# A change to a kernel

A Trainium2 kernel in raw Bass. Each change is traced through the code before it is run; then its result is given, and at the end why.

## The inputs

From the reference program:

~~~python
kernel_name = 'mk_hybrid_d1_jaxref_r8_67a14b'
~~~

The reference program's inputs, by name, type and shape:

~~~text
L0_attn_a_x: float32 [2, 2048, 128]
L0_attn_a_norm_w: float32 [128]
L0_attn_a_in_proj_w: float32 [772, 128]
L0_attn_a_conv_w: float32 [256, 4]
L0_attn_a_conv_b: float32 [256]
L0_attn_a_A_log: float32 [4]
L0_attn_a_D: float32 [4]
L0_attn_a_dt_bias: float32 [4]
L0_attn_a_out_proj_w: float32 [128, 256]
L0_attn_b_Wq: float32 [128, 128]
L0_attn_b_Wk: float32 [128, 128]
L0_attn_b_Wv: float32 [128, 128]
L0_attn_b_Wo: float32 [128, 128]
L0_ffn_norm_g: float32 [128]
L0_ffn_norm_b: float32 [128]
L0_ffn_slot_g: float32 [128]
L0_ffn_slot_b: float32 [128]
L0_ffn_scale: float32 [1]
L0_ffn_slot_embeds: float32 [16, 64, 128]
L0_ffn_Wg: float32 [16, 128, 256]
L0_ffn_bg: float32 [16, 256]
L0_ffn_Wu: float32 [16, 128, 256]
L0_ffn_bu: float32 [16, 256]
L0_ffn_Wd: float32 [16, 256, 128]
L0_ffn_bd: float32 [16, 128]
~~~

## The kernel

This version passes the check below. Parts that the changes do not touch are left out, as marked.

~~~python
import concourse.bass as bass
from concourse import mybir
from contextlib import ExitStack
F32 = mybir.dt.float32
F16 = mybir.dt.float16
ACT = mybir.ActivationFunctionType
ALU = mybir.AluOpType
AX = mybir.AxisListType
P = 128
BATCH, SEQ, DM = 2, 2048, 128
TILES = SEQ // P
NT = BATCH * TILES
LN_EPS, RMS_EPS, ATT_EPS = 1e-5, 1e-6, 1e-8
CH = 256
NH, HD = 4, 64
TAPS = 4
PROJ = 2 * CH + 2 * P
NE, SLOTS, FF = 16, 64, 256
NS = NE * SLOTS
EW = 3 * FF
SB = NS // P
AH, AD = 16, 8
AE = AD + 1
def wait(eng, sem, value):
    if isinstance(value, int) and value <= 0:
        return
    eng.wait_ge(sem, value)
# ... lines 28 to 30 left out
def periods(eng, plan, steps):
# ... lines 32 to 36 left out
    end = (steps - 2 - max(aheads)) // 2 + 1
    for i in range(-max(aheads), 4):
        body(0, i)
    with eng.Fori(2, end) as r:
        body(r, 0)
# ... lines 42 to 47 stand in the diff
    with ExitStack() as ctx:
        def sb(name, shape, dt=F32):
            return ctx.enter_context(nc.sbuf_tensor(name, shape, dt))
        def sem(name):
# ... lines 52 to 57 stand in the diff
        b_nat = sb("b_nat", [NE, 2, FF])
        bd_nat = sb("bd_nat", [NE, DM])
        se_st = sb("se_st", [P, SB, 6])
        se_half = sb("se_half", [P, 4, SB])
        se_v, se_sd, se_y, se_t = (sb(f"se_{w}", [P, 1, SB]) for w in ("v", "sd", "y", "t"))
        se_mean, se_scale = sb("se_mean", [P, SB]), sb("se_scale", [P, SB])
        cols = sb("cols", [P, 8])
        se32 = sb("se32", [P, NS])
        dskip = sb("dskip", [P, 2])
        tb = [ctx.enter_context(nc.psum_tensor(f"prep_ps{i}", [P, 512], F32)) for i in range(8)]
# ... lines 68 to 73 left out
        se_dve = sem("se_dve")
        se_root = sem("se_root")
        se_var = sem("se_var")
        se_scaled = sem("se_scaled")
        tr_done = sem("tr_done")
# ... lines 79 to 88 stand in the diff
            jobs.append((wa_nat[:, k, :], P, c.wqkvT[:, k * P:(k + 1) * P], "copy"))
        jobs.append((wa_nat[:, 3, :], P, c.waoT[:, :], "copy"))
        for which, dst in ((0, c.bgT), (1, c.buT)):
            for k in range(2):
                jobs.append((b_nat[:, which, k * P:(k + 1) * P], NE, dst[:, k, :], "copy"))
        jobs.append((bd_nat[:, :], NE, c.bdT[:, :], "copy"))
        for j in range(SB):
            jobs.append((se_nat[:, j, :], P, se32[:, j * P:(j + 1) * P], "slot"))
        first_se = len(jobs) - SB
        xf = c.x[:, :, :, :].rearrange("p b t d -> p (b t) d")
        block = ctx.enter_context(nc.Block(no_gpsimd_drain=True))
        @block.sync
        def _(sp):
            sp.dma_start(wp_nat[:, :, :], c.in_proj_w[0:PROJ, :].rearrange("(k p) d -> p k d", p=P)).then_inc(w_in, 16)
            sp.dma_start(wdt_nat[:, :], c.in_proj_w[PROJ:PROJ + NH, :]).then_inc(w_in, 16)
# ... lines 104 to 111 left out
            sp.dma_start(c.alog[:, :], c.A_log.rearrange("(a h) -> a h", a=1).broadcast_to([P, NH])).then_inc(cols_in, 16)
            sp.dma_start(c.dtb[:, :], c.dt_bias.rearrange("(a h) -> a h", a=1).broadcast_to([P, NH])).then_inc(cols_in, 16)
# ... lines 114 to 118 left out
        def _(act):
            act.dma_start(se_nat[:, :, :], c.slot_embeds.rearrange("e s d -> (e s) d")
                          .rearrange("(j p) d -> p j d", p=P)).then_inc(se_in, 16)
            for k, v in enumerate((c.norm_w, c.slot_g, c.slot_b)):
                act.dma_start(cols[:, k:k + 1], v.rearrange("(p a) -> p a", a=1)).then_inc(cols_in, 16)
            act.dma_start(cols[:, 3:4], c.scale.rearrange("(p a) -> p a", a=1).broadcast_to([P, 1])).then_inc(cols_in, 16)
# ... lines 125 to 130 left out
            for n, (src, rows, dst, how) in enumerate(jobs):
# ... lines 132 to 134 left out
                ps = tb[n % 8][:, 0:rows]
                if how == "norm":
                    nc.scalar.activation(dst, ps, ACT.Copy, scale=cols[:, 0:1]).then_inc(ev_act, 1)
                elif how == "slot":
                    nc.scalar.activation(dst, ps, ACT.Identity, scale=cols[:, 4:5], bias=cols[:, 5:6]).then_inc(ev_act, 1)
                elif how == "half":
                    nc.scalar.activation(dst, ps, ACT.Copy, scale=0.5).then_inc(ev_act, 1)
# ... lines 142 to 147 stand in the diff
            for b in range(BATCH):
                pool.dma_start(c.x[:, b, :, :], c.x_dram[b].rearrange("(t p) d -> p t d", p=P)).then_inc(x_in, 16)
            nc.gpsimd.memset(c.ident[:, :], 0.0).then_inc(masks_zero, 1)
            nc.gpsimd.memset(c.ones[:, :], 1.0).then_inc(masks_zero, 1)
            nc.gpsimd.memset(c.mask_blk[:, :, :], 1.0).then_inc(masks_zero, 1)
# ... lines 153 to 166 left out
            nc.gpsimd.tensor_tensor(c.sel[:, :], se32[:, :], c.seh[:, :], ALU.subtract).then_inc(se_lo, 1)
            pool.wait_ge(se_lo, 1)
        @block.vector
        def _(dve):
# ... lines 171 to 179 left out
            for j in range(SB):
                nc.vector.tensor_scalar(se_nat[:, j, :], se_nat[:, j, :], se_mean[:, j:j + 1], se_scale[:, j:j + 1],
                                        ALU.subtract, ALU.mult).then_inc(se_scaled, 1)
            dve.wait_ge(cols_in, 16 * 12)
            nc.vector.tensor_scalar(cols[:, 4:6], cols[:, 1:3], cols[:, 3:4], None, ALU.mult).then_inc(se_dve, 1)
            dve.wait_ge(se_dve, 9)
            nc.vector.tensor_scalar(c.dcol[:, :], dskip[:, :], 0.5, None, ALU.mult)
            dve.wait_ge(x_in, 16 * BATCH)
            with dve.Fori(0, NT // 8) as r:
# ... lines 189 to 194 stand in the diff
            pe.wait_ge(w_in, 16 * 10)
            for n, (src, rows, dst, how) in enumerate(jobs):
                if n >= 8:
                    m = n - 8
# ... lines 199 to 201 left out
                nc.tensor.transpose(tb[n % 8][:, 0:rows], src, c.ident[0:rows, 0:rows]).then_inc(tr_done, 1)
def variance(nc, dve, st, tmp, mean, sem, n):
    nc.vector.tensor_tensor(tmp[:, 0, :], st[:, :, 1], st[:, :, 4], ALU.add)
    nc.vector.tensor_tensor(tmp[:, 2, :], st[:, :, 2], st[:, :, 5], ALU.add)
    chain(dve, sem, nc.vector.tensor_tensor(tmp[:, 1, :], st[:, :, 1], st[:, :, 4], ALU.subtract), n + 1)
    nc.vector.tensor_scalar(mean, tmp[:, 0, :], 0.5, None, ALU.mult)
    chain(dve, sem, nc.vector.scalar_tensor_tensor(out=tmp[:, 1, :], in0=tmp[:, 1, :], scalar=0.25,
                                                   in1=tmp[:, 1, :], op0=ALU.mult, op1=ALU.mult), n + 2)
    chain(dve, sem, nc.vector.scalar_tensor_tensor(out=tmp[:, 3, :], in0=tmp[:, 2, :], scalar=1.0 / DM,
                                                   in1=tmp[:, 1, :], op0=ALU.mult, op1=ALU.add), n + 3)
def inverse_root(nc, dve, v, sd, y, t, outs, sem, n):
    chain(dve, sem, nc.vector.reciprocal(y, sd), n + 1)
    chain(dve, sem, nc.vector.tensor_tensor(t, y, y, ALU.mult), n + 2)
    chain(dve, sem, nc.vector.scalar_tensor_tensor(out=t, in0=t, scalar=-0.5, in1=v, op0=ALU.mult, op1=ALU.mult), n + 3)
    for out, k in outs:
        last = nc.vector.scalar_tensor_tensor(out=out, in0=t[:, k, :], scalar=1.5, in1=y[:, k, :],
                                              op0=ALU.add, op1=ALU.mult)
    return last
def row_scales(nc, c, name, norms):
    with ExitStack() as ctx:
        n = len(norms)
        half = ctx.enter_context(nc.sbuf_tensor(f"{name}_half", [P, 4, NT], F32))
        v, sd, y, t = (ctx.enter_context(nc.sbuf_tensor(f"{name}_{w}", [P, n, NT], F32)) for w in ("v", "sd", "y", "t"))
# ... lines 225 to 229 left out
        def _(dve):
            variance(nc, dve, c.st, half, c.mean[:, :], step, 0)
            for k, (out, a, b) in enumerate(norms):
                last = nc.vector.tensor_scalar(v[:, k, :], half[:, 3, :], a, b, ALU.mult, ALU.add)
# ... lines 234 to 241 left out
def moe_normalise(nc, c, name, xh, xT):
    with ExitStack() as ctx:
        def sem(what):
            return nc.alloc_semaphore(f"{name}_{what}")
        G = 4
        xn = ctx.enter_context(nc.sbuf_tensor(f"{name}_xn", [P, 2, G, DM], F32))
        xa = ctx.enter_context(nc.sbuf_tensor(f"{name}_xa", [P, 2, G * P], F32))
        ps = [ctx.enter_context(nc.psum_tensor(f"{name}_nps{i}", [P, G * P], F32)) for i in range(2)]
        xn_ready, xn_hi, xn_split = sem("xn_ready"), sem("xn_hi"), sem("xn_split")
        transposed, affine, xa_split = sem("transposed"), sem("affine"), sem("xa_split")
        xf = c.x[:, :, :, :].rearrange("p b t d -> p (b t) d")
        block = ctx.enter_context(nc.Block(no_gpsimd_drain=True))
        NG = NT // G
        @block.vector
        def _(dve):
            def normalise(g, pp):
                wait(dve, transposed, g - 1)
                wait(dve, xn_split, g - 1)
                for q in range(G):
                    t = bass.ds(g * G + q, 1)
                    last = nc.vector.tensor_scalar(xn[:, pp, q, :], xf[:, t, :], c.mean[:, t], c.s[:, t],
                                                   ALU.subtract, ALU.mult)
                last.then_inc(xn_ready, 1)
            def low(g, pp):
                dve.wait_ge(affine, g + 1)
                cols = bass.ds(g * (G * P), G * P)
                nc.vector.tensor_tensor(xT[:, 1, cols], xa[:, pp, :], xT[:, 0, cols], ALU.subtract).then_inc(xa_split, 1)
# ... lines 269 to 278 left out
        def _(pool):
            def low(g, pp):
                pool.wait_ge(xn_hi, g + 1)
                t = bass.ds(g * G, G)
                nc.gpsimd.tensor_tensor(xh[:, t, 1, :], xn[:, pp, :, :], xh[:, t, 0, :], ALU.subtract)\
                    .then_inc(xn_split, 1)
# ... lines 285 to 288 left out
            pool.wait_ge(xn_split, NG)
        @block.tensor
        def _(pe):
            def transpose(g, pp):
                pe.wait_ge(xn_ready, g + 1)
# ... lines 294 to 304 left out
        def _(act):
            def apply(g, pp):
                act.wait_ge(xn_ready, g + 1)
                nc.scalar.copy(xh[:, bass.ds(g * G, G), 0, :], xn[:, pp, :, :]).then_inc(xn_hi, 1)
# ... lines 309 to 320 left out
def moe_dispatch(nc, c, name, xh, xT, sT):
    with ExitStack() as ctx:
        def sem(what):
            return nc.alloc_semaphore(f"{name}_{what}")
        NK = SEQ // 512
# ... lines 326 to 338 left out
        SL = [ctx.enter_context(nc.psum_tensor(f"{name}_S{i}", [P, 512], F32)) for i in range(2)]
# ... lines 340 to 350 left out
        def _(pe):
            def logit(r, q, banks=range(NK)):
                i, j, b = step(r, q)
                jj = bass.ds(j * P, P)
                for k in banks:
                    wait(pe, exped, 4 * i - 3 + k)
                    cols = slice(b * SEQ + k * 512, b * SEQ + (k + 1) * 512)
# ... lines 358 to 361 left out
            def transpose(r, q, g):
# ... lines 363 to 365 left out
                for k in range(4):
                    col = (4 * g + k) * P
                    last = nc.tensor.transpose(TB[g % 2][:, k, :], e32[:, b, col:col + P], c.ident[:, :])
                last.then_inc(transposed, 1)
            def collect(r, q, g):
# ... lines 371 to 374 left out
                for k in range(4):
                    t = b * TILES + 4 * g + k
                    first, final = g == 0 and k == 0, g == NK - 1 and k == 3
# ... lines 378 to 416 left out
        def _(dve):
# ... lines 418 to 425 left out
            def low(r, q, g):
                i, j, b = step(r, q)
                dve.wait_ge(hi_ready, 4 * i + g + 1)
                nc.vector.tensor_tensor(el[:, g, :, :], TB[g % 2][:, :, :], eh[:, g, :, :], ALU.subtract)\
                    .then_inc(lo_ready, 1)
# ... lines 431 to 435 left out
            def normalise(r, q):
# ... lines 437 to 440 left out
                nc.vector.scalar_tensor_tensor(out=slots[:, b, :], in0=SL[b][:, 0:P], scalar=rs[:, b, 1:2],
                                               in1=part[:, :], op0=ALU.mult, op1=ALU.add).then_inc(slots_ready, 1)
# ... lines 443 to 464 left out
        def _(act):
# ... lines 466 to 473 left out
            def high(r, q, g):
                i, j, b = step(r, q)
                act.wait_ge(transposed, 4 * i + g + 1)
                wait(act, summed, 4 * i + g - 3)
                nc.scalar.copy(eh[:, g, :, :], TB[g % 2][:, :, :]).then_inc(hi_ready, 1)
            def affine(r, q):
# ... lines 480 to 482 left out
                ps = SL[b][:, 2 * P:3 * P]
                nc.scalar.activation(aff[:, b, :], ps, ACT.Identity, scale=c.gcol[:, 0:1], bias=c.bcol[:, 0:1])
                nc.scalar.activation(sT[:, bass.ds(j, 1), 0, b, :], ps, ACT.Identity,
                                     scale=c.gcol[:, 0:1], bias=c.bcol[:, 0:1]).then_inc(slots_out, 1)
            def body(r, q, first=False, final=False):
                def ahead(k):
                    if not final:
                        exponential(r, q + 1, k)
                high(r, q, 0)
                high(r, q, 1)
                ahead(0)
                ahead(1)
                high(r, q, 2)
                ahead(2)
                high(r, q, 3)
                if not first:
# ... lines 499 to 502 left out
            body(0, 0, first=True)
# ... lines 504 to 508 left out
            body(SB - 1, 1, final=True)
            affine(SB - 1, 1)
        @block.gpsimd
        def _(pool):
            def low(r, q):
                i, j, b = step(r, q)
                pool.wait_ge(slots_out, i + 1)
                nc.gpsimd.tensor_tensor(sT[:, bass.ds(j, 1), 1, b, :], aff[:, b, :].unsqueeze(1),
                                        sT[:, bass.ds(j, 1), 0, b, :], ALU.subtract).then_inc(slots_low, 1)
            with pool.Fori(0, SB) as r:
                low(r, 0)
                low(r, 1)
            pool.wait_ge(slots_low, STEPS)
def moe_experts(nc, c, name, sT, eo):
    with ExitStack() as ctx:
        def sem(what):
            return nc.alloc_semaphore(f"{name}_{what}")
        def sb(what, shape, dt=F32):
            return ctx.enter_context(nc.sbuf_tensor(f"{name}_{what}", shape, dt))
        def pb(what):
            return ctx.enter_context(nc.psum_tensor(f"{name}_{what}", [P, 512], F32))
        FB = FF // P
        gate, hid = sb("gate", [P, 2, 2, FB, P]), sb("hid", [P, 2, 2, FB, P])
        hh, hl = sb("hh", [P, 2, 2, FB, P], F16), sb("hl", [P, 2, 2, FB, P], F16)
        oT = sb("oT", [P, 2, BATCH, P])
        HB = [[pb(f"H{pj}{e2}").ap().rearrange("p (w k s) -> p w k s", w=2, k=FB) for e2 in range(2)]
              for pj in range(2)]
        DB = [pb(f"D{pj}").ap()[:, 0:2 * P].rearrange("p (e s) -> p e s", e=2) for pj in range(2)]
# ... lines 537 to 547 left out
                body(2 * r + 1, 1)
                body(2 * r + 2, 0)
            body(SB - 1, 1)
            body(SB, 0)
        def exists(j, ahead):
# ... lines 553 to 563 stand in the diff
                e = 2 * j + e2
                wait(pe, hid_ready, e - 3)
# ... lines 566 to 572 stand in the diff
                pe.wait_ge(hid_lo, e + 1)
# ... lines 574 to 580 stand in the diff
                pe.wait_ge(biased, j + 1)
                wait(pe, out_lo, j - 1)
                for b in range(BATCH):
                    last = nc.tensor.transpose(OB[pj][:, b, :], oT[:, pj, b, :], c.ident[:, :])
                last.then_inc(out_transposed, 1)
# ... lines 586 to 596 left out
        def _(act):
            def gelu(j, pj, e2):
                e = 2 * j + e2
                act.wait_ge(up_done, e + 1)
                wait(act, hid_ready, e - 3)
                for k in range(FB):
                    last = nc.scalar.activation(gate[:, pj, e2, k, :], HB[pj][e2][:, 0, k, :], ACT.Gelu,
                                                bias=c.bgT[:, k, bass.ds(e, 1)])
                last.then_inc(gate_ready, 1)
            def high(j, pj, e2):
                e = 2 * j + e2
                act.wait_ge(hid_ready, e + 1)
                wait(act, down_done, e - 3)
                nc.scalar.copy(hh[:, pj, e2, :, :], hid[:, pj, e2, :, :]).then_inc(hid_hi, 1)
            def out_high(j, pj):
                act.wait_ge(out_transposed, j + 1)
                nc.scalar.copy(eo[:, :, bass.ds(j, 1), 0, :], OB[pj][:, :, :]).then_inc(out_hi, 1)
            def body(j, pj):
# ... lines 615 to 619 left out
                if exists(j, 1):
                    high(j + 1, 1 - pj, 0)
                    high(j + 1, 1 - pj, 1)
            periods(act, body)
        @block.gpsimd
        def _(pool):
            def low(j, pj, e2):
                e = 2 * j + e2
                pool.wait_ge(hid_hi, e + 1)
                wait(pool, down_done, e - 3)
                nc.gpsimd.tensor_tensor(hl[:, pj, e2, :, :], hid[:, pj, e2, :, :], hh[:, pj, e2, :, :], ALU.subtract)\
                    .then_inc(hid_lo, 1)
            def body(j, pj):
                if exists(j, 1):
                    low(j + 1, 1 - pj, 0)
                    low(j + 1, 1 - pj, 1)
# ... lines 636 to 638 left out
        def _(dve):
            def hidden(j, pj, e2):
                e = 2 * j + e2
                dve.wait_ge(gate_ready, e + 1)
                wait(dve, hid_lo, e - 3)
                for k in range(FB):
                    last = nc.vector.scalar_tensor_tensor(out=hid[:, pj, e2, k, :], in0=HB[pj][e2][:, 1, k, :],
                                                          scalar=c.buT[:, k, bass.ds(e, 1)], in1=gate[:, pj, e2, k, :],
                                                          op0=ALU.add, op1=ALU.mult)
# ... lines 648 to 671 left out
def moe_combine(nc, c, name, xT, eo, store):
    with ExitStack() as ctx:
        def sem(what):
            return nc.alloc_semaphore(f"{name}_{what}")
        NK = NS // 512
# ... lines 677 to 694 left out
        def _(pe):
            def logit(r, q):
                i, t, b = step(r, q)
                wait(pe, exped, i - 1)
                tok = bass.ds(b * SEQ + t * P, P)
# ... lines 700 to 705 left out
            def transpose(r, q):
                i, t, b = step(r, q)
                pe.wait_ge(exped, i + 1)
                for g in range(2):
                    wait(pe, lo_ready, 2 * i + g - 1)
                    for k in range(4):
                        col = (4 * g + k) * P
# ... lines 713 to 727 left out
        def _(dve):
# ... lines 729 to 733 left out
            def low(g):
                def piece(r, q):
                    i, t, b = step(r, q)
                    dve.wait_ge(hi_ready, 2 * i + g + 1)
                    sl = slice(4 * g, 4 * g + 4)
                    nc.vector.tensor_tensor(el[:, b, sl, :], TB[g][:, :, :], eh[:, b, sl, :], ALU.subtract)\
                        .then_inc(lo_ready, 1)
                return piece
# ... lines 742 to 747 left out
            def add(r, q):
                i, t, b = step(r, q)
                dve.wait_ge(part_ready, i + 1)
                xt = c.x[:, b, bass.ds(t, 1), :]
                nc.vector.scalar_tensor_tensor(out=xt, in0=OB[b][:, 0:P], scalar=rs[:, b, 1:2], in1=xt,
                                               op0=ALU.mult, op1=ALU.add).then_inc(main_added, 1)
# ... lines 754 to 757 left out
            plan = ((peak, 1), (add, -2), (inverse, 0), (low(0), 0), (low(1), 0))
# ... lines 759 to 761 left out
            def add(r, q):
                i, t, b = step(r, q)
                pool.wait_ge(main_added, i + 1)
                xt = c.x[:, b, bass.ds(t, 1), :].rearrange("p a d -> p (a d)")
                nc.gpsimd.tensor_tensor(xt, xt, part[:, b, :], ALU.add).then_inc(x_ready, 1)
# ... lines 767 to 769 left out
        def _(act):
# ... lines 771 to 777 left out
            def high(g):
                def piece(r, q):
                    i, t, b = step(r, q)
                    act.wait_ge(transposed, 2 * i + g + 1)
                    wait(act, summed, i - 1)
                    nc.scalar.copy(eh[:, b, 4 * g:4 * g + 4, :], TB[g][:, :, :]).then_inc(hi_ready, 1)
                return piece
# ... lines 785 to 791 left out
            periods(act, ((partial, -2), (high(0), 0), (high(1), 0), (exponential, 1)), STEPS)
# ... lines 793 to 813 left out
def moe(nc, c, name, store=False):
    row_scales(nc, c, f"{name}_rows", [(c.s, 1 + LN_EPS, LN_EPS * LN_EPS)])
    with ExitStack() as ctx:
        xT = ctx.enter_context(nc.sbuf_tensor(f"{name}_xT", [P, 2, BATCH * SEQ], F16))
        sT = ctx.enter_context(nc.sbuf_tensor(f"{name}_sT", [P, SB, 2, BATCH, P], F16))
        eo = ctx.enter_context(nc.sbuf_tensor(f"{name}_eo", [P, BATCH, SB, 2, DM], F16))
        with ExitStack() as tokens:
            xh = tokens.enter_context(nc.sbuf_tensor(f"{name}_xh", [P, NT, 2, DM], F16))
            moe_normalise(nc, c, f"{name}_norm", xh, xT)
            moe_dispatch(nc, c, f"{name}_disp", xh, xT, sT)
        moe_experts(nc, c, f"{name}_exp", sT, eo)
        moe_combine(nc, c, f"{name}_comb", xT, eo, store)
def ssm_inputs(nc, c, name, xT, dt_half, a, ecum, etot):
    with ExitStack() as ctx:
        def sem(what):
            return nc.alloc_semaphore(f"{name}_{what}")
# ... lines 830 to 836 stand in the diff
        ps = [ctx.enter_context(nc.psum_tensor(f"{name}_ps{i}", [P, G * P], F32)) for i in range(2)]
# ... lines 838 to 844 stand in the diff
        dts = DT[:, 0:NT * NH].rearrange("p (t h) -> p t h", h=NH)
        block = ctx.enter_context(nc.Block(no_gpsimd_drain=True))
        @block.vector
        def _(dve):
            def normalise(g, pp):
                wait(dve, transposed, g - 1)
                for q in range(G):
                    t = bass.ds(g * G + q, 1)
# ... lines 853 to 882 stand in the diff
            nc.vector.scalar_tensor_tensor(out=neg[:, :, :], in0=raw[:, :, :], scalar=-1.0, in1=raw[:, :, :],
                                           op0=ALU.mult, op1=ALU.min).then_inc(neg_ready, 1)
            dve.wait_ge(act_step, 2)
            chain(dve, dve_step, nc.vector.tensor_scalar(up[:, :, :], ex[:, :, :], 1.0, None, ALU.add), 2)
            nc.vector.reciprocal(rc[:, :, :], up[:, :, :]).then_inc(neg_ready, 1)
            chain(dve, dve_step, nc.vector.tensor_scalar(neg[:, :, :], up[:, :, :], -1.0, None, ALU.add), 3)
            chain(dve, dve_step, nc.vector.tensor_tensor(ex[:, :, :], ex[:, :, :], neg[:, :, :], ALU.subtract), 4)
            chain(dve, dve_step, nc.vector.tensor_tensor(ex[:, :, :], ex[:, :, :], rc[:, :, :], ALU.mult), 5)
# ... lines 891 to 894 left out
            nc.vector.tensor_scalar(dt_half[:, :, :], raw[:, :, :], 0.5, None, ALU.mult)
            nc.vector.scalar_tensor_tensor(out=a[:, :, :], in0=raw[:, :, :], scalar=-1.0,
                                           in1=ea[:, :].unsqueeze(1).broadcast_to([P, NT, NH]),
                                           op0=ALU.mult, op1=ALU.mult).then_inc(a_ready, 1)
        @block.tensor
# ... lines 900 to 948 stand in the diff
            act.wait_ge(neg_ready, 2)
            nc.scalar.activation(lg[:, :, :], up[:, :, :], ACT.Ln).then_inc(act_step, 1)
            act.wait_ge(sums_done, 1)
            nc.scalar.activation(ecum[:, :, :].rearrange("p t h -> p (t h)"), CU[:, 0:P], ACT.Exp)
            nc.scalar.activation(etot[:, :, :].rearrange("p t h -> p (t h)"), CU[:, P:2 * P], ACT.Exp)
def ssm_scan(nc, c, name, xT, dt_half, a, ecum, etot):
    with ExitStack() as ctx:
        def sem(what):
            return nc.alloc_semaphore(f"{name}_{what}")
        def sb(what, shape):
            return ctx.enter_context(nc.sbuf_tensor(f"{name}_{what}", shape, F32))
# ... lines 960 to 965 left out
        am, dd = sb("am", [P, BATCH, NH, P]), sb("dd", [P, BATCH, NH, P])
        gm, pr = sb("gm", [P, BATCH, P]), sb("pr", [P, BATCH, NH, P])
        xt, xw = sb("xt", [P, BATCH, NH, HD]), sb("xw", [P, BATCH, NH, HD])
        bt = sb("bt", [P, 2, BATCH, P])
        st = sb("st", [P, BATCH, NH, HD])
        yo, y = sb("yo", [P, BATCH, NH, HD]), sb("y", [P, BATCH, CH])
        gd, gt = sb("gd", [P, 2, BATCH, P]), sb("gt", [P, 2, BATCH, P])
        ew = sb("ew", [P, 2, EW])
        def pb(what, shape):
            return ctx.enter_context(nc.psum_tensor(f"{name}_{what}", shape, F32))
        ZB, XB, CB = pb("ZB", [P, 2, BATCH, P]), pb("XB", [P, 2, BATCH, P]), pb("CB", [P, 2, BATCH, P])
        DB = [pb("DB0", [P, NH, P]), pb("DB1", [P, NH, P])]
# ... lines 978 to 987 left out
        yo_ready, y_ready, st_step, st_ready = sem("yo_ready"), sem("y_ready"), sem("st_step"), sem("st_ready")
        gd_ready, gt_ready = sem("gd_ready"), sem("gt_ready")
        am_ready, pr_ready = sem("am_ready"), sem("pr_ready")
        zeroed, from_state_done = sem("zeroed"), sem("from_state_done")
# ... lines 992 to 998 stand in the diff
        block = ctx.enter_context(nc.Block(no_gpsimd_drain=True))
        def at(r, q):
            return 2 * r + q, q % 2
        @block.tensor
        def _(pe):
            def project(bank, col, frees, done):
                def piece(r, q):
# ... lines 1006 to 1015 stand in the diff
                k, pp = at(r, q)
                pe.wait_ge(am_ready, k + 1)
                wait(pe, dd_ready, k)
                for b in range(BATCH):
                    last = nc.tensor.matmul(DB[b][:, :, :], c.after[:, :], am[:, b, :, :], start=True, stop=True)
# ... lines 1021 to 1048 left out
            def within(r, q):
# ... lines 1050 to 1053 left out
                for b in range(BATCH):
                    for h in range(NH):
                        col = b * CH + h * HD
                        last = nc.tensor.matmul(YB[:, col:col + HD], pr[:, b, h, :], xt[:, b, h, :], start=True, stop=True)
# ... lines 1058 to 1074 left out
            def project_out(r, q):
                k, pp = at(r, q)
                pe.wait_ge(gt_ready, k + 1)
                for b in range(BATCH):
                    for n in range(2):
                        last = nc.tensor.matmul(YB[:, b * P:(b + 1) * P], gt[:, n, b, :], c.woutT[:, n, :],
# ... lines 1081 to 1083 left out
            periods(pe, ((x_transpose, 0), (project_out, -1), (project(XB, CH, (xs_ready,), x_proj), 2),
                         (from_state, 0), (decay, 1), (within, 0), (products, 1), (increment, 0), (y_transpose, 0),
                         (project(ZB, 0, (zg_ready,), z_proj), 2),
                         (project(CB, 2 * CH, (bc_ready, gm_ready, bt_ready), bc_proj), 2)), K)
        @block.scalar
        def _(act):
# ... lines 1090 to 1103 left out
            def bc_copy(r, q):
# ... lines 1105 to 1107 left out
                nc.scalar.copy(bc[:, pp, :, :, :], CB[:, :, :, :]).then_inc(bc_ready, 1)
# ... lines 1109 to 1113 left out
            def state_part(r, q):
# ... lines 1115 to 1117 left out
                for b in range(BATCH):
                    for h in range(NH):
                        col = b * CH + h * HD
# ... lines 1121 to 1135 left out
            def b_copy(r, q):
# ... lines 1137 to 1139 left out
                nc.scalar.copy(bt[:, pp, :, :].rearrange("p b n -> p (b n)"), CBf[:, 2 * P:4 * P]).then_inc(bt_ready, 1)
            def high_weights(r, q):
                e, pp = at(r, q)
                act.wait_ge(ew_in[pp], 24 * (e - pp) + 48)
                nc.scalar.copy(c.ewh[:, bass.ds(e, 1), :], ew[:, pp, :].unsqueeze(1)).then_inc(ew_hi, 1)
# ... lines 1145 to 1148 left out
        def _(pool):
            def decays(r, q):
# ... lines 1151 to 1154 left out
                nc.gpsimd.tensor_tensor(am[:, :, :, :], upto, each, ALU.mult).then_inc(am_ready, 1)
# ... lines 1156 to 1177 left out
            def low_weights(r, q):
                e, pp = at(r, q)
                pool.wait_ge(ew_hi, e + 1)
                nc.gpsimd.tensor_tensor(c.ewl[:, bass.ds(e, 1), :], ew[:, pp, :].unsqueeze(1),
                                        c.ewh[:, bass.ds(e, 1), :], ALU.subtract).then_inc(ew_split, 1)
# ... lines 1183 to 1204 left out
        def _(dve):
            def flat(v):
                return v.rearrange("p n b t -> p (n b t)")
            def weighted_x(r, q):
# ... lines 1209 to 1212 left out
                nc.vector.tensor_tensor(
                    xt[:, :, :, :], TB[:, :].rearrange("p (b h e) -> p b h e", b=BATCH, h=NH),
                    of_tile(dt_half, k).unsqueeze(3).broadcast_to([P, BATCH, NH, HD]), ALU.mult).then_inc(xt_ready, 1)
# ... lines 1216 to 1226 left out
            def taps(r, q):
                k, pp = at(r, q)
                dve.wait_ge(tap_ready, k + 1)
                for tap in range(1, TAPS):
                    for n in range(2):
                        last = nc.vector.scalar_tensor_tensor(
                            out=cv[:, n, :, :], in0=xs[:, pp, n, :, tap:tap + P], scalar=c.convw[:, n, tap:tap + 1],
                            in1=cv[:, n, :, :], op0=ALU.mult, op1=ALU.add)
# ... lines 1235 to 1237 left out
            def z_gate(r, q):
                k, pp = at(r, q)
                dve.wait_ge(zt_ready, k + 1)
                nc.vector.scalar_tensor_tensor(out=flat(zg[:, pp, :, :, :]), in0=flat(zt[:, :, :, :]), scalar=1.0,
                                               in1=flat(ZB[:, :, :, :]), op0=ALU.add, op1=ALU.mult).then_inc(zg_ready, 1)
            def x_gate(r, q):
# ... lines 1244 to 1246 left out
                nc.vector.scalar_tensor_tensor(out=flat(xg[:, pp, :, :, :]), in0=flat(th[:, :, :, :]), scalar=1.0,
                                               in1=flat(cv[:, :, :, :]), op0=ALU.add, op1=ALU.mult).then_inc(xg_ready, 1)
            def causal(r, q):
# ... lines 1250 to 1252 left out
                nc.vector.tensor_tensor(gm[:, :, :], CBf[:, 0:BATCH * P].rearrange("p (b t) -> p b t", b=BATCH),
                                        c.upto[:, :].unsqueeze(1).broadcast_to([P, BATCH, P]), ALU.mult)\
# ... lines 1255 to 1269 left out
            def gate(r, q):
                k, pp = at(r, q)
                dve.wait_ge(yT_done, k + 1)
                for n in range(2):
                    last = nc.vector.scalar_tensor_tensor(
                        out=gd[:, n, :, :].rearrange("p b t -> p (b t)"),
                        in0=xg[:, pp, n, :, :].rearrange("p b t -> p (b t)"), scalar=c.dcol[:, n:n + 1],
                        in1=YB[:, n * BATCH * P:(n + 1) * BATCH * P], op0=ALU.mult, op1=ALU.add)
                chain(dve, gd_ready, last, k + 1)
                wait(dve, out_done, k)
                nc.vector.tensor_tensor(gt[:, :, :, :], gd[:, :, :, :], zg[:, pp, :, :, :], ALU.mult)\
                    .then_inc(gt_ready, 1)
            dve.wait_ge(zeroed, 2)
            periods(dve, ((weighted_x, 0), (residual, -1), (taps, 1), (z_gate, 1), (x_gate, 1), (add_up, 0),
                          (causal, 1), (update, 0), (gate, 0), (stats, -1)), K)
# ... lines 1285 to 1293 stand in the diff
def linear_attention(nc, c):
    row_scales(nc, c, "att_rows", [(c.r1, 1.0, LN_EPS)])
    with ExitStack() as ctx:
        def sem(what):
            return nc.alloc_semaphore(f"att_{what}")
        def sb(what, shape):
            return ctx.enter_context(nc.sbuf_tensor(f"att_{what}", shape, F32))
        KV = AH * AE * AD
        HE = AH * AE
        HEADS = ((0, 6), (6, 11), (11, 16))
        PARTS = len(HEADS)
        shift = sb("shift", [P, NT])
        xn, xT = sb("xn", [P, 2, DM]), sb("xT", [P, 2, P])
        ex, qk = sb("ex", [P, 2, 2 * DM]), sb("qk", [P, 2, 2 * DM])
        neg = sb("neg", [P, 2 * DM])
        vx, kv = sb("vx", [P, 2, AH, AE]), sb("kv", [P, 2, KV])
        qT, st = sb("qT", [P, 2, P]), sb("st", [P, BATCH, HE])
        w, half = sb("w", [P, 2, HE, AD]), sb("half", [P, 2, HE, AD // 2])
# ... lines 1312 to 1314 left out
        o, oT = sb("o", [P, 2, DM]), sb("oT", [P, 2, P])
        def pb(what):
            return ctx.enter_context(nc.psum_tensor(f"att_{what}", [P, 512], F32))
# ... lines 1318 to 1321 left out
        xn_ready, x_transposed, xT_ready, qkv_done = sem("xn_ready"), sem("x_transposed"), sem("xT_ready"), sem("qkv_done")
# ... lines 1323 to 1335 left out
        def _(pe):
            def x_transpose(r, q):
                i, t, b = at(r, q)
                pe.wait_ge(xn_ready, i + 1)
                wait(pe, xT_ready, i)
                nc.tensor.transpose(XB[:, 0:P], xn[:, b, :], c.ident[:, :]).then_inc(x_transposed, 1)
            def project(r, q):
                i, t, b = at(r, q)
                pe.wait_ge(xT_ready, i + 1)
                wait(pe, qk_ready, i)
                nc.tensor.matmul(QB[:, 0:3 * DM], xT[:, b, :], c.wqkvT[:, :], start=True, stop=True)\
                    .then_inc(qkv_done, 1)
            def q_transpose(r, q):
# ... lines 1349 to 1351 left out
                nc.tensor.transpose(QT[:, 0:P], qk[:, b, 0:DM], c.ident[:, :]).then_inc(q_transposed, 1)
            def increment(r, q):
# ... lines 1354 to 1356 left out
                nc.tensor.matmul(SB_[:, 0:HE], qk[:, b, DM:2 * DM], vx[:, b, :, :], start=True, stop=True)\
# ... lines 1358 to 1387 left out
        def _(act):
            def normalise(r, q):
# ... lines 1390 to 1392 left out
                nc.scalar.activation(xn[:, b, :], c.x[:, b, bass.ds(t, 1), :].rearrange("p a d -> p (a d)"),
                                     ACT.Identity, scale=c.r1[:, tt], bias=shift[:, tt]).then_inc(xn_ready, 1)
            def o_copy(r, q):
# ... lines 1396 to 1398 left out
                nc.scalar.copy(oT[:, b, :], OB[:, 0:P]).then_inc(oT_ready, 1)
            def x_copy(r, q):
# ... lines 1401 to 1403 left out
                nc.scalar.copy(xT[:, b, :], XB[:, 0:P]).then_inc(xT_ready, 1)
            def q_copy(r, q):
# ... lines 1406 to 1408 left out
                nc.scalar.copy(qT[:, b, :], QT[:, 0:P]).then_inc(qT_ready, 1)
# ... lines 1410 to 1419 left out
            def inter_copy(r, q):
# ... lines 1421 to 1423 left out
                nc.scalar.copy(inter[:, b, :], INTER).then_inc(inter_ready, 1)
# ... lines 1425 to 1456 left out
        def _(dve):
            def features(r, q):
# ... lines 1459 to 1465 left out
                nc.vector.scalar_tensor_tensor(out=qk[:, b, :], in0=QB[:, 0:2 * DM], scalar=0.0, in1=ex[:, b, :],
                                               op0=ALU.max, op1=ALU.add).then_inc(qk_ready, 1)
            def read(r, q):
                i, t, b = at(r, q)
                wait(dve, folded, i - 1)
                for n, (lo, hi) in enumerate(HEADS):
# ... lines 1472 to 1474 left out
                    nc.vector.tensor_tensor(
                        w[:, b, lo * AE:hi * AE, :].rearrange("p (h e) d -> p h e d", e=AE),
                        CUM[n][:, 0:(hi - lo) * AE * AD].rearrange("p (h e d) -> p h e d", e=AE, d=AD),
                        qb, ALU.mult).then_inc(w_ready, 1)
            def reduce(r, q):
# ... lines 1480 to 1482 left out
                nc.vector.tensor_reduce(own[:, :, :].rearrange("p h e -> p (h e)"), half[:, b, :, :], AX.X, ALU.add)\
# ... lines 1484 to 1497 left out
            def output(r, q):
# ... lines 1499 to 1501 left out
                nc.vector.tensor_tensor(o[:, b, :].rearrange("p (h e) -> p h e", e=AD), num[:, :, 0:AD],
                                        rden[:, :].unsqueeze(2).broadcast_to([P, AH, AD]), ALU.mult).then_inc(o_ready, 1)
            def mask_increment(r, q):
# ... lines 1505 to 1507 left out
                nc.vector.tensor_tensor(inc[:, :], SB_[:, 0:HE], c.mask_blk[:, :, :].rearrange("p h e -> p (h e)"),
                                        ALU.mult).then_inc(inc_masked, 1)
# ... lines 1510 to 1518 left out
            nc.vector.scalar_tensor_tensor(out=shift[:, :], in0=c.mean[:, :], scalar=-1.0, in1=c.r1[:, :],
                                           op0=ALU.mult, op1=ALU.mult).then_inc(shift_ready, 1)
# ... lines 1521 to 1524 left out
def build(nc, c, stages):
    with ExitStack() as ctx:
        def sb(name, shape, dt=F32):
            return ctx.enter_context(nc.sbuf_tensor(name, shape, dt))
        c.x = sb("x_res", [P, BATCH, TILES, DM])
        c.ident, c.ones = sb("ident", [P, P]), sb("ones", [P, P])
# ... lines 1531 to 1537 stand in the diff
        c.ewh, c.ewl = sb("ewh", [P, NE, EW], F16), sb("ewl", [P, NE, EW], F16)
        c.gcol, c.bcol = sb("gcol", [P, 1]), sb("bcol", [P, 1])
        c.convw, c.convb, c.dcol = sb("convw", [P, 2, TAPS]), sb("convb", [P, 2]), sb("dcol", [P, 2])
        c.alog, c.dtb = sb("alog", [P, NH]), sb("dtb", [P, NH])
        c.mean, c.r1, c.s = sb("mean", [P, NT]), sb("r1", [P, NT]), sb("s", [P, NT])
# ... lines 1543 to 1553 left out
def kernel(**inputs):
# ... lines 1555 to 1561 left out
    for name, short in NAMES.items():
        a = _np.ascontiguousarray(inputs[name])
        arrays[f"in_{short}"] = a
        args[short] = nc.dram_tensor(f"in_{short}", a.shape, _mybir.dt.from_np(a.dtype), kind="ExternalInput").ap()
    core.__dict__.update(args)
    core.out_dram = nc.dram_tensor("out", (BATCH, SEQ, DM), _mybir.dt.float32, kind="ExternalOutput").ap()
# ... lines 1568 to 1570 left out
~~~

## The check

Each version is built for the chip and then run in the instruction-level simulator with its race detector on. The run must end, and the outputs must be finite and agree with the reference within bounds. A version can fail by a data race, a semaphore race, a deadlock, NaN or inf, wrong values, a read of memory that it has not written, or a refusal by the build. The simulator fills memory that was never written with NaN and refuses most reads of bytes that still belong to an earlier tile. The race detector takes semaphore waits and drains, with what follows from them, as order. Queue order serves between TensorE's matmuls and transposes, except in the row-tile case below; on another engine it does not order a compute instruction's write after an earlier compute instruction's read, whatever the distance. It also counts as data races, when nothing orders them, two engines on one PSUM bank and 32-partition quadrant, reads included; two matmuls from different row tiles of one tiling mode into one bank and quadrant; and two Pool instructions in which different Q7 cores both read or both write the same 16 partitions, the cores being counted from each operand's start partition. A wait on an engine's compute instruction covers its earlier compute instructions. Most reads of SBUF or PSUM bytes last written under another tensor's name are refused, padding included.

## Change 1, to the kernel above

~~~diff
--- before.py
+++ after.py
@@ -42,6 +42,11 @@
         body(r, 1)
     for i in range(2 * end, steps - min(aheads)):
         body(0, i)
+def split_product(nc, out, left, right, first=True, final=True):
+    (lh, ll), (rh, rl) = left, right
+    nc.tensor.matmul(out, lh, rh, start=first, stop=False)
+    nc.tensor.matmul(out, lh, rl, start=False, stop=False)
+    return nc.tensor.matmul(out, ll, rh, start=False, stop=final)
 class Core:
     pass
 def prepare(nc, c):
@@ -52,6 +57,7 @@
             return nc.alloc_semaphore(name)
         wp_nat = sb("wp_nat", [P, PROJ // P, DM])
         wdt_nat = sb("wdt_nat", [NH, DM])
+        wpT = sb("wpT", [P, PROJ + NH])
         wout_nat = sb("wout_nat", [DM, CH])
         wa_nat = sb("wa_nat", [P, 4, DM])
         se_nat = sb("se_nat", [P, SB, DM])
@@ -79,10 +85,11 @@
         ev_act = sem("ev_act")
         se_hi = sem("se_hi")
         se_lo = sem("se_lo")
+        wp_hi = sem("wp_hi")
         jobs = []
         for k in range(PROJ // P):
-            jobs.append((wp_nat[:, k, :], P, c.wpT[:, k * P:(k + 1) * P], "norm"))
-        jobs.append((wdt_nat[:, :], NH, c.wpT[:, PROJ:PROJ + NH], "norm"))
+            jobs.append((wp_nat[:, k, :], P, wpT[:, k * P:(k + 1) * P], "norm"))
+        jobs.append((wdt_nat[:, :], NH, wpT[:, PROJ:PROJ + NH], "norm"))
         for k in range(2):
             jobs.append((wout_nat[:, k * P:(k + 1) * P], P, c.woutT[:, k, :], "half"))
         for k in range(3):
@@ -142,6 +149,7 @@
                 else:
                     nc.scalar.copy(dst, ps).then_inc(ev_act, 1)
             act.wait_ge(ev_act, len(jobs))
+            nc.scalar.copy(c.wph[:, :], wpT[:, :]).then_inc(wp_hi, 1)
             nc.scalar.copy(c.seh[:, :], se32[:, :]).then_inc(se_hi, 1)
         @block.gpsimd
         def _(pool):
@@ -189,6 +197,8 @@
                 for q in range(8):
                     t = bass.ds(8 * r + q, 1)
                     nc.vector.bn_stats(c.st[:, t, :], xf[:, t, :])
+            dve.wait_ge(wp_hi, 1)
+            nc.vector.tensor_tensor(c.wpl[:, :], wpT[:, :], c.wph[:, :], ALU.subtract)
         @block.tensor
         def _(pe):
             pe.wait_ge(masks_ready, 1)
@@ -553,11 +563,6 @@
             return not isinstance(j, int) or 0 <= j + ahead < SB
         @block.tensor
         def _(pe):
-            def split_product(out, whole_w, whole_x, first, final):
-                (wh, wl), (xh, xl) = whole_w, whole_x
-                nc.tensor.matmul(out, wh, xh, start=first, stop=False)
-                nc.tensor.matmul(out, wh, xl, start=False, stop=False)
-                return nc.tensor.matmul(out, wl, xh, start=False, stop=final)
             def weights(e, col):
                 return [w[:, bass.ds(e, 1), col:col + P].rearrange("p a m -> p (a m)") for w in (c.ewh, c.ewl)]
             def up(j, pj, e2):
@@ -566,7 +571,7 @@
                 rows = [sT[:, bass.ds(j, 1), half, :, e2 * SLOTS:(e2 + 1) * SLOTS] for half in range(2)]
                 for which in range(2):
                     for k in range(FB):
-                        last = split_product(HB[pj][e2][:, which, k, :], weights(e, which * FF + k * P), rows, True, True)
+                        last = split_product(nc, HB[pj][e2][:, which, k, :], weights(e, which * FF + k * P), rows)
                 last.then_inc(up_done, 1)
             def down(j, pj, e2):
                 e = 2 * j + e2
@@ -574,7 +579,7 @@
                 if e2 == 0:
                     wait(pe, biased, j - 1)
                 for k in range(FB):
-                    last = split_product(DB[pj][:, e2, :], weights(e, 2 * FF + k * P),
+                    last = split_product(nc, DB[pj][:, e2, :], weights(e, 2 * FF + k * P),
                                          (hh[:, pj, e2, k, :], hl[:, pj, e2, k, :]), k == 0, k == FB - 1)
                 last.then_inc(down_done, 1)
             def to_slots(j, pj):
@@ -830,7 +835,7 @@
         def sb(what, shape):
             return ctx.enter_context(nc.sbuf_tensor(f"{name}_{what}", shape, F32))
         G, NG = 4, NT // 4
-        xn, xa = sb("xn", [P, 2, G, DM]), sb("xa", [P, 2, G * P])
+        xn = sb("xn", [P, 2, G, DM])
         gain, shift = sb("gain", [P, NT]), sb("shift", [P, NT])
         raw, neg, ex, up, lg, rc = (sb(n, [P, NT, NH]) for n in ("raw", "neg", "ex", "up", "lg", "rc"))
         ea = sb("ea", [P, NH])
@@ -838,7 +843,7 @@
         DT = ctx.enter_context(nc.psum_tensor(f"{name}_DT", [P, 512], F32))
         CU = ctx.enter_context(nc.psum_tensor(f"{name}_CU", [P, 512], F32))
         xn_ready, gain_ready, transposed = sem("xn_ready"), sem("gain_ready"), sem("transposed")
-        xa_ready, xT_ready, dt_done = sem("xa_ready"), sem("xT_ready"), sem("dt_done")
+        xh_ready, xT_ready, dt_done = sem("xh_ready"), sem("xT_ready"), sem("dt_done")
         dve_step, neg_ready, act_step, a_ready, sums_done = (
             sem("dve_step"), sem("neg_ready"), sem("act_step"), sem("a_ready"), sem("sums_done"))
         xf = c.x[:, :, :, :].rearrange("p b t d -> p (b t) d")
@@ -853,30 +858,19 @@
                     last = nc.vector.tensor_scalar(xn[:, pp, q, :], xf[:, t, :], c.mean[:, t], c.s[:, t],
                                                    ALU.subtract, ALU.mult)
                 last.then_inc(xn_ready, 1)
-            def add(g):
-                dve.wait_ge(xn_ready, g + 1)
-                for q in range(G // 2, G):
-                    t = bass.ds(g * G + q, 1)
-                    nc.vector.tensor_scalar(xf[:, t, :], xf[:, t, :], gain[:, t], shift[:, t], ALU.mult, ALU.add)
-            def keep(g, pp):
-                dve.wait_ge(xa_ready, g + 1)
-                nc.vector.tensor_copy(xT[:, bass.ds(g * (G * P), G * P)], xa[:, pp, :]).then_inc(xT_ready, 1)
-            nc.vector.tensor_scalar(gain[:, :], c.r1[:, :], 1.0, None, ALU.add)
-            nc.vector.scalar_tensor_tensor(out=shift[:, :], in0=c.mean[:, :], scalar=-1.0, in1=c.r1[:, :],
-                                           op0=ALU.mult, op1=ALU.mult).then_inc(gain_ready, 1)
-            dve.wait_ge(gain_ready, 1)
+            def low(g, pp):
+                dve.wait_ge(xh_ready, g + 1)
+                cols = bass.ds(g * (G * P), G * P)
+                nc.vector.tensor_tensor(xT[:, 1, cols], ps[pp][:, :], xT[:, 0, cols], ALU.subtract).then_inc(xT_ready, 1)
             normalise(0, 0)
             normalise(1, 1)
-            add(0)
-            keep(0, 0)
+            low(0, 0)
             with dve.Fori(0, NG // 2 - 1) as r:
                 g = 2 * r + 1
                 for q in range(2):
                     normalise(g + q + 1, q % 2)
-                    add(g + q)
-                    keep(g + q, (q + 1) % 2)
-            add(NG - 1)
-            keep(NG - 1, 1)
+                    low(g + q, (q + 1) % 2)
+            low(NG - 1, 1)
             dve.wait_ge(dt_done, NG)
             bias = c.dtb[:, :].unsqueeze(1).broadcast_to([P, NT, NH])
             chain(dve, dve_step, nc.vector.tensor_tensor(raw[:, :, :], dts, bias, ALU.add), 1)
@@ -900,49 +894,48 @@
         def _(pe):
             def transpose(g, pp):
                 pe.wait_ge(xn_ready, g + 1)
-                wait(pe, xa_ready, g - 1)
+                wait(pe, xT_ready, g - 1)
                 for q in range(G):
                     last = nc.tensor.transpose(ps[pp][:, q * P:(q + 1) * P], xn[:, pp, q, :], c.ident[:, :])
                 last.then_inc(transposed, 1)
-            def project(g, pp):
-                pe.wait_ge(xa_ready, g + 1)
+            def project(g):
+                pe.wait_ge(xT_ready, g + 1)
                 for q in range(G):
-                    last = nc.tensor.matmul(DT[:, bass.ds((g * G + q) * NH, NH)], xa[:, pp, q * P:(q + 1) * P],
-                                            c.wpT[:, PROJ:PROJ + NH], start=True, stop=True)
+                    tok = bass.ds((g * G + q) * P, P)
+                    last = split_product(nc, DT[:, bass.ds((g * G + q) * NH, NH)], (xT[:, 0, tok], xT[:, 1, tok]),
+                                         (c.wph[:, PROJ:PROJ + NH], c.wpl[:, PROJ:PROJ + NH]))
                 last.then_inc(dt_done, 1)
             transpose(0, 0)
             transpose(1, 1)
+            project(0)
             with pe.Fori(1, NG // 2) as r:
                 for q in range(2):
-                    project(2 * r + q - 2, q)
                     transpose(2 * r + q, q)
-            project(NG - 2, 0)
-            project(NG - 1, 1)
+                    project(2 * r + q - 1)
+            project(NG - 1)
             pe.wait_ge(a_ready, 1)
             av = a[:, :, :].rearrange("p t h -> p (t h)")
             nc.tensor.matmul(CU[:, 0:P], c.upto[:, :], av, start=True, stop=True)
             nc.tensor.matmul(CU[:, P:2 * P], c.ones[:, :], av, start=True, stop=True).then_inc(sums_done, 1)
         @block.scalar
         def _(act):
-            def evacuate(g, pp):
+            def high(g, pp):
                 act.wait_ge(transposed, g + 1)
-                wait(act, xT_ready, g - 1)
-                wait(act, dt_done, g - 1)
-                nc.scalar.copy(xa[:, pp, :], ps[pp][:, :]).then_inc(xa_ready, 1)
+                nc.scalar.copy(xT[:, 0, bass.ds(g * (G * P), G * P)], ps[pp][:, :]).then_inc(xh_ready, 1)
             def add(g):
                 act.wait_ge(xn_ready, g + 1)
-                for q in range(G // 2):
+                for q in range(G):
                     t = bass.ds(g * G + q, 1)
                     nc.scalar.activation(xf[:, t, :], xf[:, t, :], ACT.Identity, scale=gain[:, t], bias=shift[:, t])
             nc.scalar.activation(ea[:, :], c.alog[:, :], ACT.Exp).then_inc(act_step, 1)
             act.wait_ge(gain_ready, 1)
-            evacuate(0, 0)
+            high(0, 0)
             add(0)
-            evacuate(1, 1)
+            high(1, 1)
             add(1)
             with act.Fori(1, NG // 2) as r:
                 for q in range(2):
-                    evacuate(2 * r + q, q)
+                    high(2 * r + q, q)
                     add(2 * r + q)
             act.wait_ge(neg_ready, 1)
             nc.scalar.activation(ex[:, :, :], neg[:, :, :], ACT.Exp).then_inc(act_step, 1)
@@ -992,7 +985,7 @@
         CBf = CB[:, :, :, :].rearrange("p n b t -> p (n b t)")
         ew_in, ew_hi, ew_split = [sem("ew_in0"), sem("ew_in1")], sem("ew_hi"), sem("ew_split")
         K = TILES
-        xTb = xT[:, :].rearrange("p (b l) -> p b l", b=BATCH)
+        xTb = xT[:, :, :].rearrange("p s (b l) -> p s b l", b=BATCH)
         def of_tile(v, k):
             return v[:, :, :].rearrange("p (b t) h -> p b t h", b=BATCH)[:, :, bass.ds(k, 1), :]\
                 .rearrange("p b a h -> p (b a) h")
@@ -1006,10 +999,10 @@
                     k, pp = at(r, q)
                     for free in frees:
                         wait(pe, free, k)
-                    tok = xTb[:, :, bass.ds(k * P, P)]
+                    tokens = [xTb[:, half, :, bass.ds(k * P, P)] for half in range(2)]
                     for n in range(2):
-                        last = nc.tensor.matmul(bank[:, n, :, :], c.wpT[:, col + n * P:col + (n + 1) * P], tok,
-                                                start=True, stop=True)
+                        cols = slice(col + n * P, col + (n + 1) * P)
+                        last = split_product(nc, bank[:, n, :, :], (c.wph[:, cols], c.wpl[:, cols]), tokens)
                     last.then_inc(done, 1)
                 return piece
             def decay(r, q):
@@ -1285,9 +1278,9 @@
 def ssm(nc, c):
     row_scales(nc, c, "ssm_rows", [(c.r1, 1.0, LN_EPS), (c.s, 1 + RMS_EPS, LN_EPS * RMS_EPS)])
     with ExitStack() as ctx:
-        def sb(what, shape):
-            return ctx.enter_context(nc.sbuf_tensor(f"ssm_{what}", shape, F32))
-        xT = sb("xT", [P, BATCH * SEQ])
+        def sb(what, shape, dt=F32):
+            return ctx.enter_context(nc.sbuf_tensor(f"ssm_{what}", shape, dt))
+        xT = sb("xT", [P, 2, BATCH * SEQ], F16)
         tables = [sb(n, [P, NT, NH]) for n in ("dt_half", "a", "ecum", "etot")]
         ssm_inputs(nc, c, "ssm_in", xT, *tables)
         ssm_scan(nc, c, "ssm", xT, *tables)
@@ -1531,7 +1524,8 @@
         c.upto, c.after = sb("upto", [P, P]), sb("after", [P, P])
         c.st = sb("st", [P, NT, 6])
         c.mask_blk = sb("mask_blk", [P, AH, AE])
-        c.wpT, c.woutT = sb("wpT", [P, PROJ + NH]), sb("woutT", [P, 2, DM])
+        c.wph, c.wpl = sb("wph", [P, PROJ + NH], F16), sb("wpl", [P, PROJ + NH], F16)
+        c.woutT = sb("woutT", [P, 2, DM])
         c.wqkvT, c.waoT = sb("wqkvT", [P, 3 * DM]), sb("waoT", [P, DM])
         c.seh, c.sel = sb("seh", [P, NS], F16), sb("sel", [P, NS], F16)
         c.bgT, c.buT, c.bdT = sb("bgT", [P, 2, NE]), sb("buT", [P, 2, NE]), sb("bdT", [P, NE])
~~~

### Trace

1. The hunks in order.
 - `split_product` moves to module level and takes `nc`.
 - `prepare` gains a local fp32 `wpT` [128, 772] and semaphore `wp_hi`; the weight jobs write the local `wpT`.
 - ACT adds a copy to `c.wph`; DVE adds a subtract to `c.wpl`.
 - `moe_experts` drops its inner `split_product` and calls the new one.
 - `ssm_inputs` drops `xa`, renames `xa_ready` to `xh_ready`, drops DVE `add`, `keep` and the `gain`/`shift` instructions, and adds `low`.
 - PE `transpose` waits on `xT_ready`, and `project` uses split operands, one group behind.
 - ACT `evacuate` becomes `high`, and ACT `add` covers all G tiles.
 - `ssm_scan` projects from `c.wph`/`c.wpl` and the two halves of `xT`.
 - `ssm` allocates `xT` as F16 [P, 2, 4096]; `build` replaces `c.wpT` by two F16 tensors.

2. Space. PROJ = 2*256 + 2*128 = 768, so the old `c.wpT` took 772*4 = 3088 bytes per partition. The two F16 tensors take 2*772*2 = 3088, so the persistent total is unchanged. `prepare` adds 3088 for its local `wpT`. `xT` was 4096*4 = 16384 and is now 2*4096*2 = 16384. Dropping `xa` frees 4096 in `ssm_inputs`. Growth is small and lies in `prepare` only.

3. Is `wpT` complete before `c.wph` is made? The six jobs of 128 columns and the one of NH columns fill columns 0 to 771. `act.wait_ge(ev_act, len(jobs))` stands before the new copy, so all evacuations are complete. DVE then runs `dve.wait_ge(wp_hi, 1)` before it reads both `wpT` and `c.wph`; the copy's increment covers earlier ACT writes. The write of `c.wpl` has its own bytes and no reader in this block. These accesses close on `ev_act` and `wp_hi`.

4. Expert calls. `up` formerly passed True, True, which are now the defaults; `down` still passes `k == 0, k == FB - 1`. The three matmuls have the same operands and flags, so nothing alters.

5. Operands of the new DT projection: stationary `xT[:, 0, tok]`, [128, 128] F16; moving `c.wph[:, 768:772]`, [128, 4] F16; output 4 fp32 columns of DT at `(4g + q)*4`. With g = 7, q = 3 the columns are 124..127, within the bank. Each group of three has start on its first matmul and finishes before the next group starts, so clearing written-bits across the bank disturbs no open group. The Trainium skill's PSUM page says `first_mm` clears bits and not data, so finished columns survive.

6. In the scan, `bank[:, n, :, :]` is [128, 2, 128], 256 fp32 columns, and `tokens[half]` is [128, 2, 128]. The n = 0 group closes before n = 1 starts. Shapes agree. The `frees` waits are unchanged.

7. PSUM handling between DVE, ACT and PE on `ps[pp]`. ACT `high(g)` reads after `transposed >= g + 1`. DVE `low(g)` reads after `xh_ready >= g + 1`, so the two readers of one bank are ordered. PE `transpose(g)` waits `xT_ready >= g - 1`, which means low(g-2) is complete, and through it high(g-2). For g = 2 the value is 1, low(0); for g = 7 it is 6, low(5). The bank is free each time.

8. The removed DVE block is the next item. These lines go: `nc.vector.tensor_scalar(gain[:, :], ...)`, `nc.vector.scalar_tensor_tensor(out=shift[:, :], ...).then_inc(gain_ready, 1)` and `dve.wait_ge(gain_ready, 1)`. ACT still has `act.wait_ge(gain_ready, 1)` as context, and its `add` still reads `gain[:, t]` and `shift[:, t]`. Who increments `gain_ready` now?

9. Search of the function. The semaphore is created fresh by `xn_ready, gain_ready, transposed = sem("xn_ready"), sem("gain_ready"), ...`. The DVE stream now starts normalise(0, 0), normalise(1, 1), low(0, 0), then the loop, low(7, 1), the wait on `dt_done`, and the dt chain. `normalise` increments `xn_ready`; `low` increments `xT_ready`. PE increments `transposed`, `dt_done`, `sums_done`. ACT increments `act_step` and `xh_ready`. No added line touches `gain_ready`, `gain` or `shift`. The one gap in this function is old lines 891 to 894, inside the DVE block.

10. Could that gap hold the increment and save the run? It lies after `dve.wait_ge(dt_done, NG)` and after `dve.wait_ge(act_step, 2)`. `act_step` reaches 1 from the `ea` activation, before ACT's wait on `gain_ready`; its next increment comes from the `ex` activation, long after that wait. `dt_done` needs `xT_ready`, which needs `xh_ready`, which also comes from ACT after that wait. Any increment in the gap would therefore come too late.

11. First trips with numbers. ACT: `ea` done, `act_step` = 1, then stops at `gain_ready >= 1` with value 0. DVE: normalise(0) and normalise(1) bring `xn_ready` to 2, then low(0) waits for `xh_ready >= 1`, value 0. PE: transpose(0) and transpose(1) have waits of -1 and 0, which `wait` drops; `transposed` = 2; project(0) then waits for `xT_ready >= 1`, value 0. ACT stands on a semaphore nobody raises, DVE stands on ACT and PE stands on DVE. All three stop in the first group on every schedule.

12. Does something fail earlier? In `prepare` the new accesses close in step 3, and `row_scales` is untouched. `normalise` writes `xn` slots 0 and 1 once each, and PE reads after `xn_ready`. `add` would read the uninitialised `gain` and `shift`, a read of memory that the kernel has not written, but ACT never reaches it. Nothing new is illegal as an operand.

13. Weighing: the missing producer of `gain_ready` is certain and is met in the first group of `ssm_inputs`; the read of unwritten `gain` lies behind it and is unreachable. The forecast is a run that hangs with ACT waiting on `gain_ready`.

Verdict before the run: it deadlocks (chance of passing: 2 in 100).

### Result

The version deadlocked.

~~~text
DeadlockException: Deadlock detected!
simulate(): machine quiescent with 30 timeline(s) still parked — deadlock:
  core 0 I-1092: parked on SemWait { wait: SyncWait { sync_type: semaphore, id: 97, ant_name: Some("barrier_Pool_Activation_PE_DVE_SP_release"), wait_mode: sem_ge_imm, wait_value: Some(1), wait_reg: None }, receive_overhead_ns: 0 }
  core 0 I-1093: parked on SemWait { wait: SyncWait { sync_type: semaphore, id: 96, ant_name: Some("barrier_Pool_Activation_PE_DVE_SP_gather"), wait_mode: sem_ge_imm, wait_value: Some(4), wait_reg: None }, receive_overhead_ns: 8 }
  core 0 I-459: parked on SemWait { wait: SyncWait { sync_type: semaphore, id: 121, ant_name: Some("ssm_in_xh_ready"), wait_mode: sem_ge_imm, wait_value: Some(1), wait_reg: None }, receive_overhead_ns: 7 }
  core 0 I-661: parked on SemWait { wait: SyncWait { sync_type: semaphore, id: 122, ant_name: Some("ssm_in_xT_ready"), wait_mode: sem_ge_imm, wait_value: Some(1), wait_reg: None }, receive_overhead_ns: 29 }
[cut]
~~~

## Trying a fix

Step 9 found this fault. I-459 parked on `ssm_in_xh_ready` >= 1 and I-661 on `ssm_in_xT_ready` >= 1 match step 11; ACT's own line is likely in the cut. DVE must again produce `gain` and `shift` and raise `gain_ready`, before its first wait on ACT.

~~~diff
--- before.py
+++ after.py
@@ -863,4 +863,7 @@
                 cols = bass.ds(g * (G * P), G * P)
                 nc.vector.tensor_tensor(xT[:, 1, cols], ps[pp][:, :], xT[:, 0, cols], ALU.subtract).then_inc(xT_ready, 1)
+            nc.vector.tensor_scalar(gain[:, :], c.r1[:, :], 1.0, None, ALU.add)
+            nc.vector.scalar_tensor_tensor(out=shift[:, :], in0=c.mean[:, :], scalar=-1.0, in1=c.r1[:, :],
+                                           op0=ALU.mult, op1=ALU.mult).then_inc(gain_ready, 1)
             normalise(0, 0)
             normalise(1, 1)
~~~

ACT's wait on `gain_ready` is met by the `shift` instruction, and that wait also covers the earlier write of `gain`. DVE reads neither tensor any more, so its own wait need not return. No space is added. The remaining risk is a second fault behind the hang: the split projections, the ordering on `ps` or a bound on the values. The waits on `xh_ready`, `xT_ready` and `transposed` close on paper, so a pass is likely. Chance of passing: 90 in 100.

The patched version passed the check.

The pass confirms that the restored pair ends the hang and that the race detector accepts the order on `gain`, `shift` and `ps`; the patched version was not run on a chip. The patch cures the fault and takes back only the deletion of that pair. "DVE must again produce" is too strong: another engine could. On DVE, the pair could also stand between `normalise(1, 1)` and `low(0, 0)`.

## Why change 1 failed

The rule comes from the code: a semaphore wait needs increments, enough to reach its value, that can run without that wait having passed. Before the change, the DVE instruction that fills `shift` carried the increment and stood ahead of any wait on ACT in this block. The restored pair also supplies the values that ACT's `add` reads; an increment alone would have let ACT read unwritten `gain` and `shift`.

A chip would hang too (not run): the Trainium skill's page on debugging hangs names unsatisfiable semaphore waits as a usual cause.

The trace in hindsight. Steps 8 to 11 decided it, and they hold. Step 10 met the left-out lines inside the DVE block by showing that they follow `dve.wait_ge(dt_done, NG)`, so it did not guess at them. The recount holds: NG is 8, `PROJ + NH` is 772, the last DT columns are 124 to 127, and transpose(7) waits for 6. The pass of the patched version settles, for the simulator, the open points of steps 3, 5, 6 and 7: the split weights, the DT and scan operands and the order on `ps`. The unwritten read in step 12 is absent from the patched version, which writes `gain` and `shift` first.

To carry over. When a change deletes a block of instructions, as it does when work moves to another engine, list each semaphore increment and each tensor write in the deleted lines, and check that every remaining wait and read still has a producer that can run before it.
